# A change to a kernel

A Trainium2 kernel in raw Bass. Each change is traced through the code before it is run; then its result is given, and at the end why.

## The inputs

From the reference program:

~~~python
kernel_name = 'mk_macaron_d1_jaxref_r8_90a7e0'
_drawn_inputs = setup_inputs
def setup_inputs(seed: int=0):
    np.random.seed(seed)
    _w = jnp.asarray
    def _L0_attn_setup():
        import jax, jax.numpy as jnp
        import numpy as np
        N_HEAD = 16
        EPS = 1e-05
        ROPE_BASE = 10000.0
        key = jax.random.key(seed)
        ks = jax.random.split(key, 6)
        B, T, C = (2, 256, 128)
        s = 0.02
        return {'x': jax.random.normal(ks[0], (B, T, C), dtype=jnp.float32), 'wq': jax.random.normal(ks[1], (C, C), dtype=jnp.float32) * s, 'wk': jax.random.normal(ks[2], (C, C), dtype=jnp.float32) * s, 'wv': jax.random.normal(ks[3], (C, C), dtype=jnp.float32) * s, 'wproj': jax.random.normal(ks[4], (C, C), dtype=jnp.float32) * s, 'g_rms': jnp.ones((C // N_HEAD,), dtype=jnp.float32)}
    _L0_attn_in = _L0_attn_setup()
    def _L0_ffn_setup():
        import jax, jax.numpy as jnp
        import numpy as np
        D_MODEL, D_FF, N_EXP = (128, 512, 8)
        key = jax.random.key(seed)
        ks = jax.random.split(key, 8)
        s = lambda fan_in: 1.0 / np.sqrt(fan_in)
        x = jax.random.normal(ks[0], (4, 256, D_MODEL), dtype=jnp.float32)
        Wr = jax.random.uniform(ks[1], (N_EXP, D_MODEL), jnp.float32, -s(D_MODEL), s(D_MODEL))
        br = jax.random.uniform(ks[2], (N_EXP,), jnp.float32, -s(D_MODEL), s(D_MODEL))
        W1 = jax.random.uniform(ks[3], (N_EXP, D_FF, D_MODEL), jnp.float32, -s(D_MODEL), s(D_MODEL))
        b1 = jax.random.uniform(ks[4], (N_EXP, D_FF), jnp.float32, -s(D_MODEL), s(D_MODEL))
        W2 = jax.random.uniform(ks[5], (N_EXP, D_MODEL, D_FF), jnp.float32, -s(D_FF), s(D_FF))
        b2 = jax.random.uniform(ks[6], (N_EXP, D_MODEL), jnp.float32, -s(D_FF), s(D_FF))
        return {'x': x, 'Wr': Wr, 'br': br, 'W1': W1, 'b1': b1, 'W2': W2, 'b2': b2}
    _L0_ffn_in = _L0_ffn_setup()
    _d = {'L0_attn_x': _L0_attn_in['x'], 'L0_attn_wq': _L0_attn_in['wq'], 'L0_attn_wk': _L0_attn_in['wk'], 'L0_attn_wv': _L0_attn_in['wv'], 'L0_attn_wproj': _L0_attn_in['wproj'], 'L0_attn_g_rms': _L0_attn_in['g_rms'], 'L0_ffn_Wr': _L0_ffn_in['Wr'], 'L0_ffn_br': _L0_ffn_in['br'], 'L0_ffn_W1': _L0_ffn_in['W1'], 'L0_ffn_b1': _L0_ffn_in['b1'], 'L0_ffn_W2': _L0_ffn_in['W2'], 'L0_ffn_b2': _L0_ffn_in['b2']}
    _x0 = _d['L0_attn_x']
    _d['L0_attn_x'] = jax.random.normal(jax.random.fold_in(jax.random.key(seed), 1), (16, 256, 128), dtype=_x0.dtype)
    del _x0
    return _d
def setup_inputs(seed=0):
    import zlib
    import numpy as np
    out = dict(_drawn_inputs(seed))
    spreads = {'L0_attn_g_rms': (1.0, 0.6)}
    factors = {'L0_attn_wq': 6.196, 'L0_attn_wk': 8.0, 'L0_attn_wv': 5.443, 'L0_attn_wproj': 5.307}
    for name, (base, spread) in spreads.items():
        noise = np.random.default_rng([zlib.crc32(name.encode()), seed]).standard_normal(out[name].shape)
        drawn = base * np.exp(spread * noise) if base else spread * noise
        out[name] = jnp.asarray(drawn.astype(out[name].dtype))
    for name, factor in factors.items():
        out[name] = (out[name] * factor).astype(out[name].dtype)
    return out
~~~

## The kernel

This version passes the check below. Parts that the changes do not touch are left out, as marked.

~~~python
import concourse.bass as bass
from concourse import mybir
from contextlib import ExitStack
import numpy as np
P = 128
SEQ_TILES = 2
N_SEQ = 16
N_TILES = N_SEQ * SEQ_TILES
T = SEQ_TILES * P
N_HEAD = 16
HD = P // N_HEAD
N_EXP = 8
D_FF = 512
FC = D_FF // P
EPS = 1e-5
S_TILES = N_TILES + N_EXP - 1
CH = 4
N_CHUNK = N_TILES // CH
GH = 4
N_GRP = N_HEAD // GH
R_XS = 7
R_WS = 3
R_YS = 3
LEAD = 5
SPLIT = 3 * HD
R_QK = 8
R_V = 5
MAX_LEAD = 6
QKT_LEAD = 7
FIRST = -20
N_LOT = 1 + N_CHUNK
ROW = P + 3
CAP = N_TILES * P + P
TURN_AT = {48: 0, 50: 1, 52: 2, 54: 3, 56: 4, 58: 5, 60: 6, 68: 7}
ROUTE_LOTS = ((0, 8), (8, 20), (20, 28), (28, 32))
NORM_AT = {48: 0, 54: 1, 60: 2, 68: 3}
HOT_AT = {51: 0, 57: 1, 61: 2, 69: 3}
RANK_AT = {52: 0, 58: 1, 62: 2, 70: 3}
XN4_LATE = -2
HIGH_AT = {-12: 0, -5: 1}
GATHER_STEP = [-14, -14, -10, -10, -9, -5, -3, -1, -6, -3, -2, 1, 2, 5, 6, 9, 10, 13, 14, 17, 18, 21, 22, 25]
def program(nc, x, wqkvT, wpT, g_rms, wrT, br, w1T, b1, w2T, b2,
            ident, before, ones, expert_rank, tile_start, region, rope_cos, rope_sin, out):
    F32, F32R, I32, BF16 = mybir.dt.float32, mybir.dt.float32r, mybir.dt.int32, mybir.dt.bfloat16
    ALU, ACT, AX = mybir.AluOpType, mybir.ActivationFunctionType, mybir.AxisListType.X
    ds = bass.ds
    rows = nc.dram_tensor("rows", [N_TILES * P, P + 2], F32).ap()
    slots = nc.dram_tensor("slots", [N_EXP * CAP + P, ROW], F32).ap()
    mid = nc.dram_tensor("mid", [S_TILES * P, P], F32).ap()
    x_tiles = x.rearrange("(j p) d -> p j d", p=P)
    row_tiles = rows.rearrange("(j p) d -> p j d", p=P)
    ctx = ExitStack()
    with ctx:
        def sb(name, shape, dt=F32):
            return ctx.enter_context(nc.sbuf_tensor(name, shape, dt))
        def pb(name, shape=(P, 512), dt=F32):
            return ctx.enter_context(nc.psum_tensor(name, list(shape), dt))
        def sem(name):
            return ctx.enter_context(nc.semaphore(name))
        XX = sb("XX", [P, N_TILES, ROW])
        X, Rstd, NegMr, Id = XX[:, :, 0:P], XX[:, :, P], XX[:, :, P + 1], XX[:, :, P + 2].bitcast(I32)
        XN = sb("XN", [P, 2 * SEQ_TILES, P])
        Sent = sb("Sent", [P, ROW])
        W2 = sb("W2", [P, N_EXP * D_FF])
        B2 = sb("B2", [P, N_EXP * P])
        B1rows = sb("B1rows", [N_EXP * FC, P])
        B1T = sb("B1T", [P, N_EXP * FC])
        Wqkv = sb("Wqkv", [P, 3 * P])
        Wp = sb("Wp", [P, P])
        Wr = sb("Wr", [P, N_EXP])
        Br = sb("Br", [P, N_EXP])
        I = sb("I", [P, P])
# ... lines 73 to 144 left out
        HL = sb("HL", [P, 2, 2, SEQ_TILES, N_HEAD, 4, HD], F32R)
# ... lines 146 to 152 left out
        PS = pb("PS", [P, 8, 512])
# ... lines 154 to 156 left out
        b1_in = sem("b1_in")
        w_in = sem("w_in")
        wp_in = sem("wp_in")
        step_done = sem("step_done")
# ... lines 161 to 186 left out
        b1_ready = sem("b1_ready")
        b2_ready = sem("b2_ready")
        xs_in = [sem(f"xs_in{u}") for u in range(R_XS)]
        ws_ready = sem("ws_ready")
# ... lines 191 to 222 left out
        exp_ready = sem("exp_ready")
        rden_ready = sem("rden_ready")
        const_done = sem("const_done")
        block = ctx.enter_context(nc.Block())
        N_ALL = N_SEQ * N_GRP
        END = N_ALL + 9
        N_CONST = 14
        LOT = [None, slice(0, 2), slice(2, CH)] + [slice(CH * c, CH * c + CH) for c in range(1, N_CHUNK)]
        LN = [slice(0, N_TILES)] + LOT[1:] + [slice(a, b) for a, b in ROUTE_LOTS]
        STATS_AT = {(-15, -4, 1)[c - 1] if c < 4 else 8 * c - 26: c + 2 for c in range(1, N_CHUNK)}
        ROOT_AT = {(-14, -3, 2)[c - 1] if c < 4 else 8 * c - 23: c + 2 for c in range(1, N_CHUNK)}
        POOL_LOTS = 6
        EARLY = 8
        GATHER_AT = {}
        for j in range(EARLY, N_TILES):
            GATHER_AT.setdefault(GATHER_STEP[j - EARLY], []).append(j)
        FILL = {-18: 40, -16: 1, -14: 4, -13: 0, -12: 3, -10: 4, -9: 3, -8: 3, -7: 4, -6: 3, -5: 2, -4: 2, -3: 1, -2: 2, -1: 1}
        def lot(j):
            return 1 if j < 2 else 2 + j // CH if j >= CH else 2
        HIGH, LOW = ((0, slice(0, 3, 2)), (1, slice(0, 2))), ((0, 1), (1, 2))
        def group(m):
            return 0 <= m < N_ALL
        def seq(n, lead):
            b, r = divmod(n + lead, N_GRP)
            return b if r == 0 and 0 <= b < N_SEQ else -1
        def score_bank(m, pair):
            return 4 if pair else 0 if m % 2 and group(m + MAX_LEAD) else 2
        def max_bank(m, pair):
            return 2 * ((m + pair) % 2)
        use6, use7 = {}, {}
        for n in range(FIRST, END):
            if n - 1 in TURN_AT:
                use7["lg", TURN_AT[n - 1]] = len(use7) + 1
            if n in RANK_AT:
                use7["rank", RANK_AT[n]] = len(use7) + 1
            for what, lead in (("yb", -5), ("nmaxT", 2), ("proj", -8)):
                if seq(n, lead) >= 0:
                    use7[what, seq(n, lead)] = len(use7) + 1
            if seq(n, -7) >= 0 or seq(n, 17) >= 0:
                use7["turn", n] = len(use7) + 1
            if group(n - 1) and n % 2 == 0:
                use6["yu", n // 2 - 1] = len(use6) + 1
            for what, lead in (("qkv0", 16), ("qkv1", 14)):
                if seq(n, lead) >= 0:
                    use6[what, seq(n, lead)] = len(use6) + 1
            if n in TURN_AT:
                use6["xt", TURN_AT[n]] = len(use6) + 1
            if group(n + QKT_LEAD):
                use7["qkT", n + QKT_LEAD] = len(use7) + 1
        def count(first, n, u):
            return len([t for t in range(first, n + 1) if t % R_YS == u])
        @block.sync
        def _(sp):
            for dst, src in ((I, ident), (Wr, wrT)):
                sp.dma_start(dst[:], src).then_inc(turn_in, 16)
            for c in range(N_CHUNK):
                a, b = c * CH, (c + 1) * CH
                sp.dma_start(X[:, a:b, :], x_tiles[:, a:b, :]).then_inc(x_in[c], 16)
            for dst, src in ((Ones, ones), (Br, br.partition_broadcast(P)), (Before, before),
                             (Rank, expert_rank), (Start, tile_start), (Region, region)):
                sp.dma_start(dst[:], src).then_inc(route_in, 16)
            sp.dma_start(B1rows[:], b1.rearrange("(r p) -> r p", p=P)).then_inc(b1_in, 16)
            for dst, src in ((W1, w1T), (W2, w2T), (B2, b2.partition_broadcast(P)), (Wqkv, wqkvT),
                             (G8, g_rms.partition_broadcast(P)), (Cos, rope_cos), (Sin, rope_sin)):
                sp.dma_start(dst[:], src).then_inc(w_in, 16)
            for g in range(N_GRP):
                for h in range(GH):
                    at = 2 * GH * HD * (g // 2) + 2 * HD * h + HD * (g % 2)
                    sp.dma_start(Wp[at:at + HD, :], wpT[HD * (GH * g + h):HD * (GH * g + h + 1), :]).then_inc(wp_in, 16)
            sp.wait_ge(ln_shift, 1)
            for c in range(N_CHUNK):
                a, b = c * CH, (c + 1) * CH
                sp.dma_start(row_tiles[:, a:b, :], XX[:, a:b, 0:P + 2]).then_inc(rows_out[c], 16)
            sp.wait_ge(const_done, N_CONST)
            sp.dma_start(slots[N_EXP * CAP:N_EXP * CAP + P, :], Sent[:]).then_inc(sent_out, 16)
            for s in range(S_TILES):
                sp.wait_ge(y_ready, s + 1)
                sp.dma_start(mid[s * P:(s + 1) * P, :], Ys[:, s % R_YS, :]).then_inc(y_kept[s % R_YS], 16)
            for b in range(N_SEQ):
                sp.wait_ge(emptied7, use7["nmaxT", b])
                for g in range(N_GRP):
                    sp.dma_start(QkT[SPLIT:P:32, (N_GRP * b + g) % R_QK, 0, :].bitcast(F32),
                                 NmaxT[g:P:32, b % 2, :].bitcast(F32)).then_inc(max_in[(N_GRP * b + g) % R_QK], 16)
            sp.wait_ge(sent_ready, 1)
            for e in range(N_EXP):
                first = sp.value_load(SentI[0:1, e:e + 1], min_val=0, max_val=N_EXP * CAP - P)
                sp.dma_start(slots[ds(first, P), :], Sent[:]).then_inc(sent_out, 16)
            sp.wait_ge(slots_ready, 2)
            sp.wait_ge(lot_out, 16 * N_TILES)
            sp.wait_ge(sent_out, 16 * (N_EXP + 1))
            for t in range(S_TILES):
                n = S_TILES + t
                if t >= R_XS:
                    sp.wait_ge(y_out[(n - R_XS) % R_YS], 16 * count(S_TILES, n - R_XS, (n - R_XS) % R_YS))
                first = sp.value_load(OffI[0:1, t:t + 1], min_val=0, max_val=N_EXP * CAP)
                sp.dma_start(Xs[:, t % R_XS, :], slots[ds(first, P), :]).then_inc(x2_in[t % R_XS], 16)
            for u in range(R_YS):
                sp.wait_ge(y_out[u], 16 * count(S_TILES, 2 * S_TILES - 1, u))
        @block.gpsimd
        def _(pool):
# ... lines 323 to 339 left out
            def gather_all():
                def gather(t):
# ... lines 342 to 344 left out
                    pool.indirect_dma_start(
                        Xs[:, u, 0:P + 2], None, rows,
                        bass.IndirectOffsetOnAxis(ap=TokI[:, t:t + 1], axis=0),
                        bounds_check=N_TILES * P - 1, oob_is_err=False).then_inc(xs_in[u], 16)
# ... lines 349 to 351 left out
                for t in range(S_TILES):
                    gather(t)
            def place(i):
                pool.wait_ge(lot_ready, i + 1)
                for j in range(*ROUTE_LOTS[i]):
                    pool.indirect_dma_start(
                        slots, bass.IndirectOffsetOnAxis(ap=SlotI[:, j:j + 1], axis=0),
                        XX[:, j, :], None,
                        bounds_check=N_EXP * CAP - 1, oob_is_err=False).then_inc(lot_out, 16)
            def scatter(t):
                n = S_TILES + t
                pool.wait_ge(y_ready, n + 1)
                pool.indirect_dma_start(
                    out, bass.IndirectOffsetOnAxis(ap=Xs[:, t % R_XS, P + 2:P + 3].bitcast(I32), axis=0),
                    Ys[:, n % R_YS, :], None,
                    bounds_check=N_TILES * P - 1, oob_is_err=False).then_inc(y_out[n % R_YS], 16)
            def fetch(j):
                pool.indirect_dma_start(
                    X[:, j, :], None, mid,
                    bass.IndirectOffsetOnAxis(ap=SlotI[:, j:j + 1], axis=0),
                    bounds_check=S_TILES * P - 1, oob_is_err=False).then_inc(mid_in[lot(j)], 16)
            def lot_layernorm(i):
# ... lines 374 to 381 left out
                pt(Dm[:, r], Dm[:, r], Dm[:, r], ALU.mult).then_inc(lot_terms, 1)
                ps(Mean[:, r], Mean[:, r], 0.5, None, ALU.mult)
                ps(Var[:, r], Var[:, r], 1.0 / P, EPS, ALU.mult, ALU.add)
                pool.wait_ge(lot_terms, done + 2)
                ps(Dm[:, r], Dm[:, r], 0.25, None, ALU.mult).then_inc(lot_terms, 1)
                pool.wait_ge(lot_terms, done + 3)
                pt(Var[:, r], Var[:, r], Dm[:, r], ALU.add).then_inc(ln_var, 1)
# ... lines 389 to 394 left out
            def rope(b, tt):
                u = b % 2
                pool.wait_ge(emptied6, use6[f"qkv{tt}", b])
                if b >= 2:
                    pool.wait_ge(rn_ready, b - 1)
                if b >= 1:
                    pool.wait_ge(rot_ready, SEQ_TILES * (b - 1) + tt + 1)
                heads = QkRaw[:, u, :, tt, :].rearrange("p q (h d) -> p q h d", d=HD)
                nc.gpsimd.tensor_tensor(Rot[:, u, :, tt, :].rearrange("p q (h d) -> p q h d", d=HD), heads,
                                        RopeA[:, tt].unsqueeze(2).to_broadcast([P, 2, N_HEAD, HD]), ALU.mult)
                half = HD // 2
                swapped = RotB[:, :, tt, :].rearrange("p q (h d) -> p q h d", d=HD)
                for a, c in ((0, half), (half, 0)):
                    last = nc.gpsimd.tensor_tensor(swapped[:, :, :, a:a + half], heads[:, :, :, c:c + half],
                                                   RopeB[:, tt, :, a:a + half].unsqueeze(2).to_broadcast([P, 2, N_HEAD, half]),
                                                   ALU.mult)
                last.then_inc(rot_terms, 1)
                pool.wait_ge(rot_terms, 2 * b + tt + 1)
                nc.gpsimd.tensor_tensor(Rot[:, u, :, tt, :], Rot[:, u, :, tt, :], RotB[:, :, tt, :], ALU.add).then_inc(rot_ready, 1)
            def split(b):
                u = b % 2
                pool.wait_ge(rn_ready, b + 1)
                pool.wait_ge(hl_ready, b)
                if b >= 2:
                    pool.wait_ge(filled7, use7["qkT", N_GRP * (b - 2) + N_GRP - 1])
                n = SEQ_TILES * N_HEAD
                if b >= len(HIGH_AT):
                    for qk, slots in HIGH:
                        hl = HL[:, u, qk].rearrange("p t h s d -> p (t h) s d")
                        last = nc.gpsimd.tensor_tensor(hl[:, :, slots, :],
                                                       Rn[:, u, n * qk:n * qk + n].unsqueeze(2).to_broadcast([P, n, 2, HD]),
                                                       Zero[:].unsqueeze(1).unsqueeze(1).to_broadcast([P, n, 2, HD]), ALU.add)
                    last.then_inc(hi_ready, 1)
                pool.wait_ge(hi_ready, b + 1)
                for qk, lo in LOW:
                    hl = HL[:, u, qk].rearrange("p t h s d -> p (t h) s d")
                    last = nc.gpsimd.tensor_tensor(hl[:, :, lo, :], Rn[:, u, n * qk:n * qk + n],
                                                   hl[:, :, 0, :].bitcast(F32), ALU.subtract)
                last.then_inc(hl_ready, 1)
            for n in range(FIRST, END):
                if STATS_AT.get(n - 1, 0) >= POOL_LOTS:
                    lot_layernorm(STATS_AT[n - 1])
                if seq(n, 16) >= 0:
                    rope(seq(n, 16), 0)
                if seq(n, 11) > 0:
                    split(seq(n, 11))
                if seq(n, 14) >= 0:
                    rope(seq(n, 14), 1)
                for j in GATHER_AT.get(n, ()):
                    fetch(j)
                if n in RANK_AT:
                    place(RANK_AT[n])
            for t in range(S_TILES):
                scatter(t)
        @block.tensor
        def _(pe):
            def turn_chunk(c, bank):
                for u in range(CH):
                    last = nc.tensor.transpose(PS[:, bank, u * P:(u + 1) * P], X[:, CH * c + u, :], I[:])
                last.then_inc(filled6 if bank == 6 else xnT_ps, 1)
            def logits(k, c, bank):
                if k == 0:
                    pe.wait_ge(xnT_ready, c + 1)
                else:
                    pe.wait_ge(emptied6, use6["xt", c])
                    pe.wait_ge(emptied7, use7["lg", c] - 1)
                at = 0 if k else c * CH * N_EXP
                for u in range(CH):
                    last = nc.tensor.matmul(PS[:, bank, at + u * N_EXP:at + (u + 1) * N_EXP],
                                            XnT[:, c % 2, u * P:(u + 1) * P], Wr[:],
                                            start=True, stop=True)
                last.then_inc(filled7 if k else logits_ps, 1)
            def totals():
                pe.wait_ge(totals_ready, 1)
                tot = Seen[:, N_TILES - 1, :]
                nc.tensor.matmul(PS[:, 3, 0:N_EXP], Before[:], tot, start=True, stop=True)
                nc.tensor.matmul(PS[:, 3, N_EXP:2 * N_EXP], Ones[:], tot, start=True, stop=True).then_inc(counts_ps, 1)
            def rank(i):
                pe.wait_ge(totals_ready, i + 2)
                pe.wait_ge(emptied7, use7["rank", i] - 1)
                tot = [Seen[:, b - 1, :] for a, b in ROUTE_LOTS]
                last = nc.tensor.matmul(PS[:, 7, 0:N_EXP], Before[:], tot[i], start=True, stop=(i == 0))
                for s in range(i):
                    last = nc.tensor.matmul(PS[:, 7, 0:N_EXP], Ones[:], tot[s], start=False, stop=(s == i - 1))
                if i == len(ROUTE_LOTS) - 1:
                    for s in range(i + 1):
                        last = nc.tensor.matmul(PS[:, 7, N_EXP:2 * N_EXP], Ones[:], tot[s], start=(s == 0), stop=(s == i))
                last.then_inc(filled7, 1)
# ... lines 483 to 491 left out
            def experts(k):
                K0 = k * S_TILES
                def x_transpose(t):
                    n = K0 + t
                    pe.wait_ge(xr_ready, n + 1)
                    if n >= 2:
                        pe.wait_ge(xsT_ready, n - 1)
                    nc.tensor.transpose(PS[:, n % 2, 0:P], Xr[:, n % 2, :], I[:]).then_inc(xsT_ps, 1)
                def up(t):
                    n = K0 + t
                    pe.wait_ge(xsT_ready, n + 1)
                    pe.wait_ge(ws_ready, n + 1)
                    if n >= 2:
                        pe.wait_ge(hA_ready, n - 1)
                        pe.wait_ge(hB_ready, n - 1)
                    for c in range(FC):
                        last = nc.tensor.matmul(PS[:, 2 + 2 * (n % 2) + c // 2, (c % 2) * P:(c % 2 + 1) * P],
                                                Ws[:, n % R_WS, c * P:(c + 1) * P], XsT[:, n % 2, :],
                                                start=True, stop=True)
                    last.then_inc(h_ps, 1)
                def down(t):
                    n = K0 + t
                    e = pe.value_load(ExpI[0:1, t:t + 1], min_val=0, max_val=N_EXP - 1)
                    pe.wait_ge(hA_ready, n + 1)
                    pe.wait_ge(hB_ready, n + 1)
                    if n >= 2:
                        pe.wait_ge(y_ready, n - 1)
                    for c in range(FC):
                        last = nc.tensor.matmul(PS[:, 6 + n % 2, 0:P], HsT[:, n % 2, c, :],
                                                W2[:, ds(e * D_FF + c * P, P)], start=(c == 0), stop=(c == FC - 1))
                    last.then_inc(y_ps, 1)
                pe.wait_ge(slots_ready, k + 1)
                x_transpose(0)
                for t in range(S_TILES + 1):
                    if t < S_TILES:
                        up(t)
                    if t + 1 < S_TILES:
                        x_transpose(t + 1)
                    if t >= 1:
                        down(t - 1)
            def fill_const(count):
                for _ in range(count):
                    nc.tensor.matmul(PS[:, 7, :], Col[:], Col[:].unsqueeze(1).to_broadcast([P, 4, P]), start=True, stop=True)
# ... lines 535 to 553 left out
            fill_const(14)
            pe.wait_ge(w_in, 16 * 7)
            experts(0)
            def project_qkv(b, tt):
# ... lines 558 to 577 left out
            def max_scores(m, pair):
                if pair == 0:
                    pe.wait_ge(emptied7, use7["qkT", m])
                if pair == 0 and m:
                    pe.wait_ge(smax_ready, 2 * m)
                if pair == 1 and group(m - MAX_LEAD):
                    pe.wait_ge(exp_ready, 2 * (m - MAX_LEAD) + 1)
                elif pair == 1 and m:
                    pe.wait_ge(smax_ready, 2 * m - 1)
                for tt in range(SEQ_TILES):
                    for h in (2 * pair, 2 * pair + 1):
                        rows = slice(32 * h, 32 * h + SPLIT)
                        last = nc.tensor.matmul(PS[:, max_bank(m, pair) + h % 2, tt * T:(tt + 1) * T],
                                                QkT[rows, m % R_QK, 0, tt * P:(tt + 1) * P],
                                                QkT[rows, m % R_QK, 1, :], start=True, stop=True)
                last.then_inc(smax_ps, 1)
# ... lines 594 to 600 left out
            def scores(m):
                b, g = divmod(m, N_GRP)
                pe.wait_ge(max_in[m % R_QK], 16 * (m // R_QK + 1))
                pe.wait_ge(smax_ready, min(2 * (m + MAX_LEAD - 1) + 1, 2 * N_ALL))
                if m:
                    pe.wait_ge(exp_ready, 2 * m)
                for c in range(SEQ_TILES):
                    for h in range(GH):
                        rows = slice(32 * h, 32 * h + SPLIT + 1)
                        last = nc.tensor.matmul(PS[:, score_bank(m, h // 2) + h % 2, c * T:(c + 1) * T],
                                                QkT[rows, m % R_QK, 1, c * P:(c + 1) * P],
                                                QkT[rows, m % R_QK, 0, :], start=True, stop=True)
                last.then_inc(score_ps, 1)
# ... lines 614 to 629 left out
                for tt in range(SEQ_TILES):
                    for p in range(2):
                        at = (2 * tt + p) * P
                        last = nc.tensor.transpose(PS[:, 7, at:at + P], YuT[:, (2 * b + p) % N_GRP, tt * P:(tt + 1) * P], I[:])
                last.then_inc(filled7, 1)
            def turn(n):
                b, c = seq(n, -7), seq(n, 17)
                if b >= 0:
                    pe.wait_ge(emptied7, use7["yb", b])
                    for tt in range(SEQ_TILES):
                        last = nc.tensor.transpose(PS[:, 7, tt * P:(tt + 1) * P], Yn[:, tt, :], I[:])
                if c >= 0:
                    pe.wait_ge(xn_seq, c + 1)
                    for tt in range(SEQ_TILES):
                        last = nc.tensor.transpose(PS[:, 7, T + tt * P:T + (tt + 1) * P], XN[:, SEQ_TILES * (c % 2) + tt, :], I[:])
                last.then_inc(filled7, 1)
            def project(b):
                pe.wait_ge(emptied7, use7["turn", N_GRP * b + 7])
                for tt in range(SEQ_TILES):
                    last = nc.tensor.matmul(PS[:, 7, tt * P:(tt + 1) * P], YnT[:, tt * P:(tt + 1) * P], Wp[:],
                                            start=True, stop=True)
                last.then_inc(filled7, 1)
            def fill(n):
                for _ in range(FILL.get(n, 0)):
                    nc.tensor.matmul(PS[:, 5, :], AtCol[:, 0, :], AtCol[:, 0:4, :].rearrange("p j d -> p (j d)"),
                                     start=True, stop=True)
            pe.wait_ge(wp_in, 16 * N_HEAD)
            for n in range(FIRST, END):
                fill(n)
                if group(n):
                    scores(n)
                if n - 1 in TURN_AT:
                    logits(1, TURN_AT[n - 1], 7)
                if n in RANK_AT:
                    rank(RANK_AT[n])
                if group(n + MAX_LEAD):
                    max_scores(n + MAX_LEAD, 0)
                if n >= min(TURN_AT):
                    for what, lead in (("yb", -5), ("nmaxT", 2), ("proj", -8)):
                        if seq(n, lead) >= 0:
                            pe.wait_ge(emptied7, use7[what, seq(n, lead)] - 1)
                    if ("turn", n) in use7:
                        pe.wait_ge(emptied7, use7["turn", n] - 1)
                if seq(n, -5) >= 0:
                    y_transpose(seq(n, -5))
                if seq(n, 2) >= 0:
                    max_transpose(seq(n, 2))
                if seq(n, -8) >= 0:
                    project(seq(n, -8))
                if ("turn", n) in use7:
                    turn(n)
                if group(n - 1):
                    values(n - 1)
                if group(n + QKT_LEAD) and not group(n - 1):
                    qk_transpose(n + QKT_LEAD)
                if group(n + MAX_LEAD):
                    max_scores(n + MAX_LEAD, 1)
                if group(n + QKT_LEAD) and group(n - 1):
                    qk_transpose(n + QKT_LEAD)
                if seq(n, 16) >= 0:
                    project_qkv(seq(n, 16), 0)
                if seq(n, 14) >= 0:
                    project_qkv(seq(n, 14), 1)
                if n in TURN_AT:
                    c = TURN_AT[n]
                    pe.wait_ge(emptied7, use7["proj", 2 * c + 1])
                    pe.wait_ge(emptied6, use6["xt", c] - 1)
                    turn_chunk(c, 6)
            experts(1)
        @block.scalar
        def _(act):
            def copy(dst, src):
                return nc.scalar.activation(dst, src, ACT.Copy)
            def inverse_deviation(i):
                r = LN[i]
                act.wait_ge(ln_var, i + 1)
                nc.scalar.activation(LnVar[:, r], Var[:, r], ACT.Ln).then_inc(ln_log, 1)
                act.wait_ge(ln_log, i + 1)
                nc.scalar.activation(Rstd[:, r], LnVar[:, r], ACT.Exp, scale=-0.5).then_inc(ln_rstd, 1)
            def chunk_copy(k, c, bank):
                if k == 0:
                    act.wait_ge(xnT_ps, c + 1)
                    if c >= 2:
                        act.wait_ge(logits_ps, c - 1)
                else:
                    act.wait_ge(filled6, use6["xt", c])
                    if c >= 2:
                        act.wait_ge(filled7, use7["lg", c - 2])
                copy(XnT[:, c % 2, :], PS[:, bank, :]).then_inc(emptied6 if k else xnT_ready, 1)
            def ids():
                act.wait_ge(at_tile, 1)
                act.wait_ge(const_done, N_CONST)
                nc.scalar.activation(Ids[:, :, 1, :], AtTile[:], ACT.Copy, scale=Row[:, 0:1]).then_inc(ids_ready, 1)
            def experts(k):
                K0 = k * S_TILES
                def x_evacuate(t):
                    n = K0 + t
                    act.wait_ge(xsT_ps, n + 1)
                    if n >= 2:
                        act.wait_ge(h_ps, n - 1)
                    copy(XsT[:, n % 2, :], PS[:, n % 2, 0:P]).then_inc(xsT_ready, 1)
                def relu(t):
                    n = K0 + t
                    act.wait_ge(h_ps, n + 1)
                    act.wait_ge(bs_ready, k + 1)
                    if n >= 2:
                        act.wait_ge(y_ps, n - 1)
                    for c in range(2):
                        last = nc.scalar.activation(HsT[:, n % 2, c, :], PS[:, 2 + 2 * (n % 2), c * P:(c + 1) * P],
                                                    ACT.Relu, bias=Bs[:, t, c:c + 1])
                    last.then_inc(hA_ready, 1)
                def w_copy(t):
                    n = K0 + t
                    e = act.value_load(ExpI[0:1, t:t + 1], min_val=0, max_val=N_EXP - 1)
                    if n >= R_WS:
                        act.wait_ge(h_ps, n - R_WS + 1)
                    copy(Ws[:, n % R_WS, :], W1[:, ds(e * D_FF, D_FF)]).then_inc(ws_ready, 1)
                act.wait_ge(slots_ready, k + 1)
                act.wait_ge(w_in, 16 * 7)
                for t in range(R_WS):
                    w_copy(t)
                x_evacuate(0)
                for t in range(S_TILES):
                    relu(t)
                    if t + 1 < S_TILES:
                        x_evacuate(t + 1)
                    if t + R_WS < S_TILES:
                        w_copy(t + R_WS)
# ... lines 758 to 857 left out
        def _(dve):
            def link(ins):
                links[0] += 1
                ins.then_inc(step_done, 1)
                dve.wait_ge(step_done, links[0])
            links = [0]
            tt_, ts_ = nc.vector.tensor_tensor, nc.vector.tensor_scalar
            def stats(r, done):
                for j in range(r.start, r.stop):
                    last = nc.vector.bn_stats(St[:, j, :], X[:, j, :])
                last.then_inc(done, 1)
            def layernorm(i):
# ... lines 870 to 876 left out
                link(tt_(Var[:, r], St[:, r, 2], St[:, r, 5], ALU.add))
                ts_(Mean[:, r], Mean[:, r], 0.5, None, ALU.mult)
                link(tt_(Dm[:, r], Dm[:, r], Dm[:, r], ALU.mult))
                link(nc.vector.scalar_tensor_tensor(out=Var[:, r], in0=Dm[:, r], scalar=P / 4.0, in1=Var[:, r],
                                                    op0=ALU.mult, op1=ALU.add))
                ts_(Var[:, r], Var[:, r], 1.0 / P, EPS, ALU.mult, ALU.add).then_inc(ln_var, 1)
            def logit_shift(i):
                r = slice(*ROUTE_LOTS[i - 1]) if i else slice(0, N_TILES)
                shape = [P, r.stop - r.start, N_EXP]
                dve.wait_ge(ln_rstd, N_LOT + 1 + i if i else 1)
                nc.vector.scalar_tensor_tensor(out=NegMr[:, r], in0=Mean[:, r], scalar=-1.0, in1=Rstd[:, r],
                                               op0=ALU.mult, op1=ALU.mult).then_inc(ln_shift, 1)
                dve.wait_ge(ln_shift, i + 1)
                if i == 0:
                    dve.wait_ge(route_in, 16 * 6)
                    dve.wait_ge(wr_sum, 1)
                    link(nc.vector.tensor_copy(WrSum[:], PS[:, 5, 0:N_EXP]))
                link(tt_(Shift[:, r], NegMr[:, r].unsqueeze(2).to_broadcast(shape), WrSum[:].unsqueeze(1).to_broadcast(shape), ALU.mult))
                link(tt_(Shift[:, r], Shift[:, r], Br[:].unsqueeze(1).to_broadcast(shape), ALU.add))
            def one_hot(r, logits):
                shape = [P, r.stop - r.start, N_EXP]
                over_experts = lambda a: a.unsqueeze(2).to_broadcast(shape)
                ranks = Rank[:].unsqueeze(1).to_broadcast(shape)
                link(tt_(Lg[:, r], logits, over_experts(Rstd[:, r]), ALU.mult))
                link(tt_(Lg[:, r], Lg[:, r], Shift[:, r], ALU.add))
                link(nc.vector.tensor_reduce(Mx[:, r], Lg[:, r], AX, ALU.max))
                link(tt_(Hot[:, r], Lg[:, r], over_experts(Mx[:, r]), ALU.is_ge))
                link(tt_(Lg[:, r], Hot[:, r], ranks, ALU.mult))
                link(nc.vector.tensor_reduce(Mx[:, r], Lg[:, r], AX, ALU.max))
                link(tt_(Hot[:, r], ranks, over_experts(Mx[:, r]), ALU.is_equal))
                for e in range(N_EXP):
                    last = nc.vector.tensor_tensor_scan(Seen[:, r, e], OneCol[:, r], Hot[:, r, e], 0.0, ALU.mult, ALU.add)
                last.then_inc(totals_ready, 1)
# ... lines 910 to 915 left out
            def ends(counts):
                shift = P.bit_length() - 1
                link(ts_(PadI[:], counts, float(P - 1), None, ALU.add))
                link(ts_(PadI[:], PadI[:], shift, shift, ALU.logical_shift_right, ALU.logical_shift_left))
                link(nc.vector.tensor_copy(Pad[:], PadI[:]))
                link(nc.vector.tensor_tensor_scan(End[:], OneCol[:, 0:N_EXP], Pad[:], 0.0, ALU.mult, ALU.add))
            shape_t = [P, S_TILES, N_EXP]
            def tile_experts():
                link(tt_(ExpC[:], End[:].unsqueeze(1).to_broadcast(shape_t),
                         Start[:].unsqueeze(2).to_broadcast(shape_t), ALU.is_le))
                link(nc.vector.tensor_reduce(ExpF[:], ExpC[:], AX, ALU.add))
                link(ts_(ExpF[:], ExpF[:], float(N_EXP - 1), None, ALU.min))
                return nc.vector.tensor_copy(ExpI[:], ExpF[:])
            def tile_biases():
                wide = [P, S_TILES, FC, N_EXP]
                link(tt_(ExpC[:], Rank[:].unsqueeze(1).to_broadcast(shape_t),
                         ExpF[:].unsqueeze(2).to_broadcast(shape_t), ALU.add))
                link(ts_(ExpC[:], ExpC[:], float(N_EXP), None, ALU.is_equal))
                link(tt_(Bw[:], B1T[:].rearrange("p (e c) -> p c e", c=FC).unsqueeze(1).to_broadcast(wide),
                         ExpC[:].unsqueeze(2).to_broadcast(wide), ALU.mult))
                nc.vector.tensor_reduce(Bs[:].rearrange("p t c -> p (t c)"), Bw[:].rearrange("p t c e -> p (t c) e"),
                                        AX, ALU.add).then_inc(bs_ready, 1)
            def take_logits(c):
                dve.wait_ge(filled7, use7["lg", c])
                nc.vector.tensor_copy(Lg[:, CH * c:CH * c + CH].rearrange("p j e -> p (j e)"),
                                      PS[:, 7, 0:CH * N_EXP]).then_inc(emptied7, 1)
            def take_ranks(i):
                dve.wait_ge(filled7, use7["rank", i])
                if i == len(ROUTE_LOTS) - 1:
                    link(nc.vector.tensor_copy(Counts[:], PS[:, 7, N_EXP:2 * N_EXP]))
                nc.vector.scalar_tensor_tensor(out=Base[:], in0=PS[:, 7, 0:N_EXP], scalar=-1.0, in1=Region[:],
                                               op0=ALU.add, op1=ALU.add).then_inc(emptied7, 1)
            def place(i):
                dve.wait_ge(emptied7, use7["rank", i])
                slot_numbers(slice(*ROUTE_LOTS[i])).then_inc(lot_ready, 1)
            def tile_table():
                tt_(SentI[:], Counts[:], Region[:], ALU.add).then_inc(sent_ready, 1)
                ends(Counts[:])
                link(tile_experts())
                link(ts_(Gap[:], Pad[:], -1.0, float(CAP), ALU.mult, ALU.add))
                link(tt_(ExpOff[:], ExpC[:], Gap[:].unsqueeze(1).to_broadcast(shape_t), ALU.mult))
                link(nc.vector.tensor_reduce(OffF[:], ExpOff[:], AX, ALU.add))
                link(tt_(OffF[:], OffF[:], Start[:], ALU.add))
                ts_(OffI[:], OffF[:], float(N_EXP * CAP), None, ALU.min).then_inc(slots_ready, 1)
                tile_biases()
            def route():
                every = slice(0, N_TILES)
                dve.wait_ge(logits_ps, N_CHUNK)
                one_hot(every, PS[:, 2, 0:N_TILES * N_EXP].rearrange("p (j e) -> p j e", e=N_EXP))
                dve.wait_ge(counts_ps, 1)
                ends(PS[:, 3, N_EXP:2 * N_EXP])
                link(nc.vector.scalar_tensor_tensor(out=Base[:], in0=End[:], scalar=-1.0, in1=Pad[:],
                                                    op0=ALU.add, op1=ALU.subtract))
                link(tt_(Base[:], Base[:], PS[:, 3, 0:N_EXP], ALU.add))
                link(slot_numbers(every))
                ts_(Mod[:], SlotI[:], P - 1, None, ALU.bitwise_and)
                link(ts_(Div[:], SlotI[:], P.bit_length() - 1, None, ALU.logical_shift_right))
                nc.vector.tensor_copy(ModF[:], Mod[:])
                dve.wait_ge(const_done, N_CONST)
                link(nc.vector.tensor_copy(DivF[:], Div[:]))
                wide = [P, N_TILES, S_TILES]
                tt_(AtTile[:], TileCol[:].unsqueeze(1).to_broadcast(wide),
                    DivF[:].unsqueeze(2).to_broadcast(wide), ALU.is_equal).then_inc(at_tile, 1)
                dve.wait_ge(at_tile, 1)
                tt_(Ids[:, :, 0, :], AtTile[:], FromEnd[:].unsqueeze(2).to_broadcast(wide), ALU.mult).then_inc(ids_ready, 1)
                for a in range(0, N_TILES, N_TILES // 2):
                    b = a + N_TILES // 2
                    wide = [P, N_TILES // 2, P]
                    tt_(AtCol[:, a:b, :], Col[:].unsqueeze(1).to_broadcast(wide),
                        ModF[:, a:b].unsqueeze(2).to_broadcast(wide), ALU.is_equal).then_inc(at_col, 1)
                tile_experts().then_inc(slots_ready, 1)
                dve.wait_ge(tok_ps, 1)
                link(nc.vector.tensor_copy(TokLo[:], PS[:, 3, S_TILES:2 * S_TILES]))
                link(nc.vector.scalar_tensor_tensor(out=TokF[:], in0=PS[:, 3, 0:S_TILES], scalar=-float(P), in1=TokLo[:],
                                                    op0=ALU.mult, op1=ALU.add))
                ts_(TokI[:], TokF[:], float(N_TILES * P), None, ALU.add).then_inc(tok_ready, 1)
                dve.wait_ge(b1_ready, 1)
                tile_biases()
                dve.wait_ge(w_in, 16 * 7)
                ts_(B2[:], B2[:], 0.5, None, ALU.mult).then_inc(b2_ready, 1)
                dve.wait_ge(b2_ready, 1)
            def experts(k):
                K0 = k * S_TILES
                def scale(t):
                    n = K0 + t
                    u = t % R_XS
                    dve.wait_ge([xs_in, x2_in][k][u], 16 * (t // R_XS + 1))
                    if n >= 2:
                        dve.wait_ge(xsT_ps, n - 1)
                    ts_(Xr[:, n % 2, :], Xs[:, u, 0:P], Xs[:, u, P:P + 1], Xs[:, u, P + 1:P + 2],
                        ALU.mult, ALU.add).then_inc(xr_ready, 1)
                def load(t):
                    e = dve.value_load(ExpI[0:1, t:t + 1], min_val=0, max_val=N_EXP - 1)
                    xs = Xs[:, t % R_XS, 0:P]
                    tt_(xs, xs, B2[:, ds(e * P, P)], ALU.add).then_inc(xb_ready, 1)
                def relu(t):
                    n = K0 + t
                    dve.wait_ge(h_ps, n + 1)
                    dve.wait_ge(bs_ready, k + 1)
                    if n >= 2:
                        dve.wait_ge(y_ps, n - 1)
                    for c in range(2, FC):
                        last = ts_(HsT[:, n % 2, c, :], PS[:, 3 + 2 * (n % 2), (c - 2) * P:(c - 1) * P],
                                   Bs[:, t, c:c + 1], 0.0, ALU.add, ALU.max)
                    last.then_inc(hB_ready, 1)
                def output(t):
                    n = K0 + t
                    dve.wait_ge(y_ps, n + 1)
                    dve.wait_ge(xb_ready, n + 1)
                    if n >= R_YS:
                        if n - R_YS < S_TILES:
                            dve.wait_ge(y_kept[n % R_YS], 16 * count(0, n - R_YS, n % R_YS))
                        else:
                            dve.wait_ge(y_out[n % R_YS], 16 * count(S_TILES, n - R_YS, n % R_YS))
                    nc.vector.scalar_tensor_tensor(out=Ys[:, n % R_YS, :], in0=PS[:, 6 + n % 2, 0:P], scalar=0.5,
                                                   in1=Xs[:, t % R_XS, 0:P],
                                                   op0=ALU.mult, op1=ALU.add).then_inc(y_ready, 1)
                scale(0)
                scale(1)
                load(0)
                for t in range(S_TILES + 1):
                    if t < S_TILES:
                        relu(t)
                    if t + 2 < S_TILES:
                        scale(t + 2)
                    if t + 1 < S_TILES:
                        load(t + 1)
                    if t >= 1:
                        output(t - 1)
# ... lines 1045 to 1070 left out
            def xn(b):
# ... lines 1072 to 1074 left out
                for j in range(SEQ_TILES * b, SEQ_TILES * (b + 1)):
                    last = ts_(XN[:, j % (2 * SEQ_TILES), :], X[:, j, :], Mean[:, j:j + 1], Rstd[:, j:j + 1],
                               ALU.subtract, ALU.mult)
                last.then_inc(xn_seq, 1)
            def sums(b):
# ... lines 1080 to 1085 left out
                dve.wait_ge(ss_sum, b + 1)
                ts_(Ss[:, u], Ss[:, u], 1.0 / HD, EPS, ALU.mult, ALU.add).then_inc(ss_ready, 1)
            def normalise(b):
                u = b % 2
# ... lines 1090 to 1096 left out
            def low(b):
                u, n = b % 2, SEQ_TILES * N_HEAD
                dve.wait_ge(hi_ready, b + 1)
                for qk, lo in LOW:
                    hl = HL[:, u, qk].rearrange("p t h s d -> p (t h) s d")
                    last = tt_(hl[:, :, lo, :], Rn[:, u, n * qk:n * qk + n], hl[:, :, 0, :].bitcast(F32), ALU.subtract)
                last.then_inc(hl_ready, 1)
            def maxima(m, pair):
                b, g = divmod(m, N_GRP)
                dve.wait_ge(smax_ps, 2 * m + pair + 1)
                if b >= 2:
                    dve.wait_ge(filled7, use7["nmaxT", b - 2])
                at = 64 * pair + g
                nc.vector.tensor_reduce(Smax[:, b % 2, :, at:at + 33:32].rearrange("p t h -> p h t"),
                                        PS[:, max_bank(m, pair):max_bank(m, pair) + 2, :].rearrange("p h (t s) -> p h t s", s=T),
                                        AX, ALU.max).then_inc(smax_ready, 1)
            def y_normalise(b):
                dve.wait_ge(filled7, use7["yb", b])
                yb = PS[:, 7, :].rearrange("p (n r) -> p n r", r=32)[:, :, 0:2 * (HD + 1)].rearrange("p n (j r) -> p n j r", j=2)
                nc.vector.reciprocal(Rden[:], yb[:, :, :, HD]).then_inc(rden_ready, 1)
                dve.wait_ge(rden_ready, b + 1)
                if b >= 1:
                    dve.wait_ge(filled7, use7["turn", N_GRP * (b - 1) + 7])
                tt_(Yn[:].rearrange("p t (n j d) -> p (t n) j d", j=2, d=HD), yb[:, :, :, 0:HD],
                    Rden[:].unsqueeze(3).to_broadcast([P, SEQ_TILES * N_HEAD // 2, 2, HD]), ALU.mult)\
                    .then_inc(emptied7, 1)
            def residual(b):
                dve.wait_ge(filled7, use7["proj", b])
                xs = X[:, SEQ_TILES * b:SEQ_TILES * (b + 1), :]
                tt_(xs, PS[:, 7, 0:T].rearrange("p (t d) -> p t d", d=P), xs, ALU.add).then_inc(emptied7, 1)
                dve.wait_ge(emptied7, use7["proj", b])
                stats(slice(SEQ_TILES * b, SEQ_TILES * b + SEQ_TILES), stats_done)
            for n in range(FIRST, END):
                if n - 1 in TURN_AT:
                    take_logits(TURN_AT[n - 1])
                if n in RANK_AT:
                    take_ranks(RANK_AT[n])
                if group(n + MAX_LEAD):
                    maxima(n + MAX_LEAD, 0)
                if seq(n, -5) >= 0:
                    y_normalise(seq(n, -5))
                if seq(n, -8) >= 0:
                    residual(seq(n, -8))
                if group(n + MAX_LEAD):
                    maxima(n + MAX_LEAD, 1)
                if seq(n, 20) >= 0 and n != XN4_LATE - 2:
                    xn(seq(n, 20))
                if n == XN4_LATE:
                    xn(4)
                if n == FIRST:
                    reload(2)
                    layernorm(2)
                if n in STATS_AT:
                    reload(STATS_AT[n])
                    if STATS_AT[n] < POOL_LOTS:
                        layernorm(STATS_AT[n])
                if seq(n, 13) >= 0:
                    sums(seq(n, 13))
                if seq(n, 11) >= 0 and n != -7:
                    normalise(seq(n, 11))
                if n == -11:
                    low(0)
                if n == -6:
                    normalise(1)
                if n in NORM_AT:
                    layernorm(N_LOT + 1 + NORM_AT[n])
                if n in HOT_AT:
                    i = HOT_AT[n]
                    logit_shift(i + 1)
                    one_hot(slice(*ROUTE_LOTS[i]), Lg[:, slice(*ROUTE_LOTS[i])])
                if n in RANK_AT:
                    place(RANK_AT[n])
            tile_table()
            experts(1)
def kernel(**inputs):
    import concourse.bacc as bacc
    from concourse.bass_utils import run_bass_kernel_spmd
    def lay(a):
        return np.ascontiguousarray(a)
    a = {n.replace("L0_attn_", "").replace("L0_ffn_", ""): np.asarray(v) for n, v in inputs.items()}
    inv_freq = (1.0 / np.float32(10000.0) ** (np.arange(0, HD, 2, dtype=np.float32) / np.float32(HD))).astype(np.float32)
    freqs = np.outer(np.arange(T, dtype=np.float32), inv_freq).astype(np.float32)
    def bf16(v):
        import ml_dtypes
        return v.astype(ml_dtypes.bfloat16).astype(np.float32).reshape(SEQ_TILES, P, HD // 2).transpose(1, 0, 2)
    cos, sin = bf16(np.cos(freqs)), bf16(np.sin(freqs))
    row = np.arange(P)
    arrays = {
        "x": lay(a["x"].reshape(N_TILES * P, P)),
        "wqkvT": lay(np.concatenate([a["wq"].T, a["wk"].T, a["wv"].T], 1)),
        "wpT": lay(a["wproj"].T),
        "g_rms": lay(a["g_rms"]),
        "wrT": lay(a["Wr"].T),
        "br": lay(a["br"]),
        "w1T": lay(a["W1"].transpose(2, 0, 1).reshape(P, N_EXP * D_FF)),
        "b1": lay(a["b1"].reshape(N_EXP * D_FF)),
        "w2T": lay(a["W2"].reshape(N_EXP, P, FC, P).transpose(3, 0, 2, 1).reshape(P, N_EXP * D_FF)),
        "b2": lay(a["b2"].reshape(N_EXP * P)),
        "ident": np.eye(P, dtype=np.float32),
        "before": (row[:, None] < row[None, :]).astype(np.float32),
        "ones": np.ones((P, P), np.float32),
        "expert_rank": np.tile(N_EXP - np.arange(N_EXP, dtype=np.float32), (P, 1)),
        "tile_start": np.tile(P * np.arange(S_TILES, dtype=np.float32), (P, 1)),
        "region": np.tile(CAP * np.arange(N_EXP, dtype=np.float32), (P, 1)),
        "rope_cos": lay(np.concatenate([cos, cos], -1)),
        "rope_sin": lay(np.concatenate([sin, -sin], -1)),
    }
    nc = bacc.Bacc("TRN2", target_bir_lowering=False, num_devices=1)
    args = [nc.dram_tensor(n, v.shape, mybir.dt.from_np(v.dtype), kind="ExternalInput").ap() for n, v in arrays.items()]
    out = nc.dram_tensor("out", (N_TILES * P, P), mybir.dt.float32, kind="ExternalOutput").ap()
    program(nc, *args, out)
    r = run_bass_kernel_spmd(nc, [arrays], core_ids=[0])
    return r.results[0]["out"].reshape(N_SEQ, T, P)
~~~

## The check

Each version is built for the chip and then run in the instruction-level simulator with its race detector on. The run must end, and the outputs must be finite and agree with the reference within bounds. A version can fail by a data race, a semaphore race, a deadlock, NaN or inf, wrong values, a read of memory that it has not written, or a refusal by the build. The simulator fills memory that was never written with NaN and refuses most reads of bytes that still belong to an earlier tile. The race detector takes semaphore waits and drains, with what follows from them, as order. Queue order serves between TensorE's matmuls and transposes, except in the row-tile case below; on another engine it does not order a compute instruction's write after an earlier compute instruction's read, whatever the distance. It also counts as data races, when nothing orders them, two engines on one PSUM bank and 32-partition quadrant, reads included; two matmuls from different row tiles of one tiling mode into one bank and quadrant; and two Pool instructions in which different Q7 cores both read or both write the same 16 partitions, the cores being counted from each operand's start partition. A wait on an engine's compute instruction covers its earlier compute instructions. Most reads of SBUF or PSUM bytes last written under another tensor's name are refused, padding included.

## Change 1, to the kernel above

~~~diff
--- before.py
+++ after.py
@@ -35,7 +35,7 @@
 ROUTE_LOTS = ((0, 8), (8, 20), (20, 28), (28, 32))
 NORM_AT = {48: 0, 54: 1, 60: 2, 68: 3}
 HOT_AT = {51: 0, 57: 1, 61: 2, 69: 3}
-RANK_AT = {52: 0, 58: 1, 62: 2, 70: 3}
+RANK_AT = {52: 0, 58: 1, 62: 2, 69: 3}
 XN4_LATE = -2
 HIGH_AT = {-12: 0, -5: 1}
 GATHER_STEP = [-14, -14, -10, -10, -9, -5, -3, -1, -6, -3, -2, 1, 2, 5, 6, 9, 10, 13, 14, 17, 18, 21, 22, 25]
@@ -253,8 +253,6 @@
         for n in range(FIRST, END):
             if n - 1 in TURN_AT:
                 use7["lg", TURN_AT[n - 1]] = len(use7) + 1
-            if n in RANK_AT:
-                use7["rank", RANK_AT[n]] = len(use7) + 1
             for what, lead in (("yb", -5), ("nmaxT", 2), ("proj", -8)):
                 if seq(n, lead) >= 0:
                     use7[what, seq(n, lead)] = len(use7) + 1
@@ -269,6 +267,8 @@
                 use6["xt", TURN_AT[n]] = len(use6) + 1
             if group(n + QKT_LEAD):
                 use7["qkT", n + QKT_LEAD] = len(use7) + 1
+            if n in RANK_AT:
+                use7["rank", RANK_AT[n]] = len(use7) + 1
         def count(first, n, u):
             return len([t for t in range(first, n + 1) if t % R_YS == u])
         @block.sync
@@ -442,8 +442,8 @@
                     rope(seq(n, 14), 1)
                 for j in GATHER_AT.get(n, ()):
                     fetch(j)
-                if n in RANK_AT:
-                    place(RANK_AT[n])
+                if n - 1 in RANK_AT:
+                    place(RANK_AT[n - 1])
             for t in range(S_TILES):
                 scatter(t)
         @block.tensor
@@ -660,8 +660,6 @@
                     scores(n)
                 if n - 1 in TURN_AT:
                     logits(1, TURN_AT[n - 1], 7)
-                if n in RANK_AT:
-                    rank(RANK_AT[n])
                 if group(n + MAX_LEAD):
                     max_scores(n + MAX_LEAD, 0)
                 if n >= min(TURN_AT):
@@ -695,6 +693,8 @@
                     pe.wait_ge(emptied7, use7["proj", 2 * c + 1])
                     pe.wait_ge(emptied6, use6["xt", c] - 1)
                     turn_chunk(c, 6)
+                if n in RANK_AT:
+                    rank(RANK_AT[n])
             experts(1)
         @block.scalar
         def _(act):
@@ -984,6 +984,9 @@
                     tt_(AtCol[:, a:b, :], Col[:].unsqueeze(1).to_broadcast(wide),
                         ModF[:, a:b].unsqueeze(2).to_broadcast(wide), ALU.is_equal).then_inc(at_col, 1)
                 tile_experts().then_inc(slots_ready, 1)
+                dve.wait_ge(w_in, 16 * 7)
+                ts_(B2[:], B2[:], 0.5, None, ALU.mult).then_inc(b2_ready, 1)
+                dve.wait_ge(b2_ready, 1)
                 dve.wait_ge(tok_ps, 1)
                 link(nc.vector.tensor_copy(TokLo[:], PS[:, 3, S_TILES:2 * S_TILES]))
                 link(nc.vector.scalar_tensor_tensor(out=TokF[:], in0=PS[:, 3, 0:S_TILES], scalar=-float(P), in1=TokLo[:],
@@ -991,9 +994,6 @@
                 ts_(TokI[:], TokF[:], float(N_TILES * P), None, ALU.add).then_inc(tok_ready, 1)
                 dve.wait_ge(b1_ready, 1)
                 tile_biases()
-                dve.wait_ge(w_in, 16 * 7)
-                ts_(B2[:], B2[:], 0.5, None, ALU.mult).then_inc(b2_ready, 1)
-                dve.wait_ge(b2_ready, 1)
             def experts(k):
                 K0 = k * S_TILES
                 def scale(t):
@@ -1129,8 +1129,8 @@
             for n in range(FIRST, END):
                 if n - 1 in TURN_AT:
                     take_logits(TURN_AT[n - 1])
-                if n in RANK_AT:
-                    take_ranks(RANK_AT[n])
+                if n - 1 in RANK_AT:
+                    take_ranks(RANK_AT[n - 1])
                 if group(n + MAX_LEAD):
                     maxima(n + MAX_LEAD, 0)
                 if seq(n, -5) >= 0:
@@ -1164,8 +1164,8 @@
                     i = HOT_AT[n]
                     logit_shift(i + 1)
                     one_hot(slice(*ROUTE_LOTS[i]), Lg[:, slice(*ROUTE_LOTS[i])])
-                if n in RANK_AT:
-                    place(RANK_AT[n])
+                if n - 1 in RANK_AT:
+                    place(RANK_AT[n - 1])
             tile_table()
             experts(1)
 def kernel(**inputs):
~~~

### Trace

1. The diff, in order.
- `RANK_AT`: lot 3 moves from step 70 to step 69.
- `use7` numbering: `"rank"` moves from just behind `"lg"` to the end of each step, behind `"qkT"`. Semaphores `filled7`/`emptied7`, bank 7.
- Pool: `place` runs at `n - 1 in RANK_AT`. It touches `lot_ready`, `lot_out`, `SlotI`.
- Tensor: `rank(...)` moves from before `max_scores(.., 0)` to the end of the step, after `turn_chunk`. PSUM bank 7, columns 0:16.
- Vector `route`: the `w_in` wait, the halving of `B2` and the `b2_ready` pair move ahead of the `tok_ps` wait.
- Vector: `take_ranks` goes to `n - 1 in RANK_AT`, behind `take_logits`. `Base`, `Counts`, bank 7, `emptied7`.
- Vector: `place` goes to `n - 1 in RANK_AT`, incrementing `lot_ready`.

2. Constants. `N_ALL` = 16*4 = 64 and `END` = 73, so n runs from -20 to 72. Ranks are produced at n = 52, 58, 62, 69 and consumed at 53, 59, 63, 70, all inside the loop. `TURN_AT` is 48, 50, 52, 54, 56, 58, 60, 68, so logits are produced and taken at 49, 51, 53, 55, 57, 59, 61, 69.

3. The `B2` hunk. Does the earlier wait on `w_in >= 112` depend on anything the Vector engine still owes? The sync queue issues the seven `w_in` transfers before its first `wait_ge(ln_shift, 1)`, after only plain DMA starts. Nothing there waits on Vector. `B2` is written by one of the seven, and 112 is the full total of that semaphore, so every one has landed. The multiplication is in place, and `dve.wait_ge(b2_ready, 1)` remains between it and the later `load` reads. `tok_ps` comes from the tensor side (partly left out), and the printed Vector increments that could feed it, `ids_ready` and `at_col`, come before the moved block. This hunk closes.

4. `totals_ready` for `rank(i)`. It needs i + 2: one from `route`'s `one_hot`, and one per `HOT_AT`. For i = 0, `HOT_AT` gives n = 51, before the tensor's step 52. For i = 3, `HOT_AT` is 69 and the tensor waits at its step 69, while Vector's step 69 does not take rank 3. Is there a cycle at 69? Vector at 69 takes logits 7 first (tensor `logits` at 69 precedes `rank(3)`), then runs `one_hot` and reaches count 5. The tensor goes on. No cycle there.

5. Bank 7 numbering at n = 52. The uses in `use7` order:
- `n - 1` = 51 is not in `TURN_AT`, so no `"lg"`.
- `"yb"`: 47 is not a multiple of 4. `"nmaxT"`: 54 is not. `"proj"`: 44/4 = 11, yes.
- `"turn"`: seq(52,-7) has 45, and seq(52,17) has 69, neither divisible by 4.
- `"qkT"`, 59: yes.
- `"rank"`, 0: last. Call its number U.

The tensor queue at 52 follows this: `project(11)`, then `qk_transpose(59)`, then `turn_chunk(2, 6)` in bank 6, then `rank(0)`. `rank(0)` waits for `emptied7 >= U - 1` and then raises `filled7` to U. The producer order matches the numbering within the step.

6. Numbering at n = 53. `n - 1` = 52 is in `TURN_AT` with c = 2, and the `"lg"` assignment is the first in the step, so `use7["lg", 2]` = U + 1. Before the change rank 0 was numbered ahead of step 52's `"proj"` and consumed during Vector's step 52. Now it is the use immediately before logits 2.

7. Does the consumer side take U before U + 1? Vector at n = 53 runs, in printed order:
- `if n - 1 in TURN_AT: take_logits(TURN_AT[n - 1])`, whose first line is `dve.wait_ge(filled7, use7["lg", c])`, that is `filled7 >= U + 1`;
- only then `if n - 1 in RANK_AT: take_ranks(RANK_AT[n - 1])`, which waits for `filled7 >= U` and raises `emptied7` for use U.

The order is reversed against the numbering.

8. The tensor side at n = 53: `scores(53)`, then `logits(1, 2, 7)`. In the `k = 1` branch it waits for `pe.wait_ge(emptied6, use6["xt", c])` and `pe.wait_ge(emptied7, use7["lg", c] - 1)`, that is `emptied7 >= U`. That value requires the increment by `take_ranks(0)`, which stands behind `take_logits(2)` on Vector. `take_logits(2)` requires `filled7 >= U + 1`, which only `logits(1, 2, 7)` supplies. Each engine waits in its own queue for the other.

9. Can another increment lift either count? Other consumers of bank 7 (`qkT_copy`, `max_copy`, `turn_copy`, bodies left out) serve their own uses. Every use up to U - 1 accounts for `emptied7` = U - 1 under the one-increment-per-use numbering. Uses past U + 1 need tensor instructions queued behind the blocked `logits`. `filled7` is likewise raised only by tensor instructions, and the next one is the blocked one. The printed increments offer no escape, and the numbering scheme of the visible uses has one fill and one empty per use.

10. Does the run reach this point? Uses before 52 keep their numbers, since `"rank"` first appears at 52. Of the loop, only the numbers and positions from 52 onwards differ. At 52, Vector no longer has `take_ranks(0)`; it runs `maxima(58, 0)`, `residual(11)` and `maxima(58, 1)`. Those are fed by tensor work at 52 before `rank(0)`, so it moves on to 53. `rank(0)` itself has `totals_ready` = 2 from Vector's step 51 and needs only use U - 1 emptied. Nothing stops it earlier.

11. Remaining places. At n = 59 the same pair meets again (58 is in both `RANK_AT` and `TURN_AT`), with logits 5 behind rank 1. At 63 and 70 no logits are taken, so those would be clean. Vector's `place(i)` and Pool's `place` wait on `emptied7` and `lot_ready` after their producers in matching order. `Base` is written by `take_ranks(i)` before `place(i)` in the same step, with an `emptied7` wait between them. No access is seen that would race before step 53.

12. Weighing. The cross wait in steps 7 and 8 does not depend on timing: Tensor holds at `emptied7 >= U` and Vector at `filled7 >= U + 1`, on every schedule. It is the first fault met, and nothing earlier produces wrong data. The forecast is that the version stops for ever at step 53, a deadlock.

Verdict before the run: it deadlocks (chance of passing: 3 in 100).

### Result

The version deadlocked.

~~~text
DeadlockException: Deadlock detected!
simulate(): machine quiescent with 23 timeline(s) still parked — deadlock:
  Core 0: PE waits for ACT, ACT waits for PE.
  Core 0: PE is stuck at I-6468 (Matmult, kernel.py:463): emptied7 (Sem194) is 118 and must be >= 119. ACT I-10746 (Activation, kernel.py:702) would add 1, but comes 1 instruction after I-10745, where ACT is stuck; 27 more instructions would add to it.
  Core 0: ACT is stuck at I-10745 (EventSemaphore, just before kernel.py:702): filled7 (Sem193) is 119 and must be >= 122. PE I-6471 (Matmult, kernel.py:463) would add 1, but comes 3 instructions after I-6468, where PE is stuck; 26 more instructions would add to it.
  Core 0: DVE is stuck at I-13865 (TensorCopy, kernel.py:940): filled7 (Sem193) is 119 and must be >= 120. PE I-6471 (Matmult, kernel.py:463) would add 1, but comes 3 instructions after I-6468, where PE is stuck; 26 
~~~

## Trying a fix

Steps 7 and 8 found it: U is 119. PE holds at `emptied7` 118, needing 119; DVE sits in `take_logits` needing `filled7` 120. ACT's 122 follows from that block. Taking ranks before logits restores the numbered order, at step 59 too.

~~~diff
--- before.py
+++ after.py
@@ -1128,8 +1128,8 @@
                 stats(slice(SEQ_TILES * b, SEQ_TILES * b + SEQ_TILES), stats_done)
             for n in range(FIRST, END):
+                if n - 1 in RANK_AT:
+                    take_ranks(RANK_AT[n - 1])
                 if n - 1 in TURN_AT:
                     take_logits(TURN_AT[n - 1])
-                if n - 1 in RANK_AT:
-                    take_ranks(RANK_AT[n - 1])
                 if group(n + MAX_LEAD):
                     maxima(n + MAX_LEAD, 0)
~~~

Vector now empties use 119 before waiting for 120, so `logits(1, 2, 7)` can start; the same holds at 59. No count changes. At 69, `logits` and `one_hot` still precede the rank that needs them. The remaining risk is a left-out Activation copy: rank 1 now waits within step 58 for use `"nmaxT"` 15 to be emptied. Earlier `qk_transpose` calls likely needed the same order, so a pass is expected. Chance of passing: 90 in 100.

The patched version passed the check.

The run confirms that the cycle is gone, at step 59 as well, and that the left-out Activation copy on which the forecast guessed does not stop rank 1; the patched version was not run on a chip. The patch cures the fault by swapping two calls, with no added wait, and gives up no part of the change. The `B2` hunk was never tested alone.

## Why change 1 failed

`emptied7` and `filled7` are plain counts, so each engine must reach the uses of bank 7 in `use7` order; the numbering code and the waits show it. Before the change, `"rank"` was numbered and taken in its own step, and no step held both a rank and logits, so their order on Vector did not matter.

A chip would hang too (not run): the debugging page of the Trainium skill lists unsatisfiable semaphore waits as a cause of hangs.

The trace in hindsight. The forecast of a deadlock at step 53 was right, and steps 7 and 8 decided it. Step 9 left a doubt by leaning on the left-out bodies `qkT_copy`, `max_copy` and `turn_copy`; the result settles it, since Activation was itself parked and could not supply the missing empty. Step 3 also rested partly on the left-out feeder of `tok_ps`; the failing run got past `route`, and the patched version keeps the moved `B2` block. The second meeting named in step 11, at n = 59, was never reached by the failing run; the patched version reorders it with the same lines.

To carry over. When uses of a shared bank are numbered for counting semaphores and the number, the fill or the emptying of one use is moved, within a step or across steps, compare the numbering with both the producer's and the consumer's queue order wherever the moved use meets another.
